# Attention softmax denominators: pair sums merged into quads by an accumulating DMA before the ones-matmul, with the sum, reciprocal and store steps moved later

A Trainium2 kernel in raw Bass, reviewed for correctness before it was run.

## The reference

~~~python
import numpy as np
import jax
import jax.numpy as jnp
def _softmax(x, axis=-1):
    return jax.nn.softmax(x, axis=axis)
def _gelu(x):
    return jax.nn.gelu(x, approximate=True)
def _silu(x):
    return jax.nn.silu(x)
def _sigmoid(x):
    return jax.nn.sigmoid(x)
def _layernorm(x, axis=-1, eps=1e-05):
    m = jnp.mean(x, axis=axis, keepdims=True)
    v = jnp.var(x, axis=axis, keepdims=True)
    return (x - m) / jnp.sqrt(v + eps)
def _scatter_add(tgt, idx, src, axis=0):
    return tgt.at[idx].add(src)
def _segment_sum(src, seg, n):
    return jax.ops.segment_sum(src, seg, n)
kernel_name = 'mk_seq_preln_d1_jaxref_r2_cea20f'
def setup_inputs(seed: int=0):
    np.random.seed(seed)
    _w = jnp.asarray
    def _L0_attn_setup():
        import jax, jax.numpy as jnp
        import numpy as np
        import math
        D_MODEL = 512
        N_HEADS = 16
        HEAD_DIM = D_MODEL // N_HEADS
        BAND_RADIUS = 2
        BAND_VAL = 0.1
        def _band_mask(S, dtype):
            i = jnp.arange(S)
            band = (jnp.abs(i[:, None] - i[None, :]) <= BAND_RADIUS).astype(dtype) * BAND_VAL
            return band[None, None, :, :]
        key = jax.random.key(seed)
        ks = jax.random.split(key, 12)
        B, S = (4, 1024)
        scale = 1.0 / math.sqrt(D_MODEL)
        inp = {'x': jax.random.normal(ks[0], (B, S, D_MODEL), dtype=jnp.float32), 'ocr_context': jax.random.normal(ks[1], (B, S, D_MODEL), dtype=jnp.float32), 'Wq': jax.random.normal(ks[2], (D_MODEL, D_MODEL), dtype=jnp.float32) * scale, 'bq': jnp.zeros((D_MODEL,), dtype=jnp.float32), 'Wk': jax.random.normal(ks[3], (D_MODEL, D_MODEL), dtype=jnp.float32) * scale, 'bk': jnp.zeros((D_MODEL,), dtype=jnp.float32), 'Wv': jax.random.normal(ks[4], (D_MODEL, D_MODEL), dtype=jnp.float32) * scale, 'bv': jnp.zeros((D_MODEL,), dtype=jnp.float32), 'Wo': jax.random.normal(ks[5], (D_MODEL, D_MODEL), dtype=jnp.float32) * scale, 'bo': jnp.zeros((D_MODEL,), dtype=jnp.float32), 'ocr_bias': jax.random.normal(ks[6], (D_MODEL,), dtype=jnp.float32)}
        return inp
    _L0_attn_in = _L0_attn_setup()
    def _L0_ffn_setup():
        import jax, jax.numpy as jnp
        import numpy as np
        BLOCK_SIZE = 32
        FP6_E2M3_MAX = 7.5
        def _build_fp6_e2m3_grid():
            vals = set()
            for bits in range(64):
                s = bits >> 5 & 1
                e = bits >> 3 & 3
                m = bits & 7
                v = m / 8.0 if e == 0 else (1.0 + m / 8.0) * 2.0 ** (e - 1)
                vals.add(-v if s else v)
            return np.array(sorted(vals), dtype=np.float32)
        _GRID = jnp.asarray(_build_fp6_e2m3_grid())
        def _nearest_on_grid(x, grid):
            idx = jnp.clip(jnp.searchsorted(grid, x), 0, grid.shape[0] - 1)
            idx_lo = jnp.maximum(idx - 1, 0)
            v_hi = grid[idx]
            v_lo = grid[idx_lo]
            return jnp.where(jnp.abs(x - v_lo) <= jnp.abs(x - v_hi), v_lo, v_hi)
        def _mx_quantize(t, eps=1e-30):
            rows, K = t.shape
            blocks = t.reshape(rows, K // BLOCK_SIZE, BLOCK_SIZE)
            scales = jnp.maximum(jnp.max(jnp.abs(blocks), axis=-1) / FP6_E2M3_MAX, eps)
            q = _nearest_on_grid(blocks / scales[..., None], _GRID)
            return (q, scales)
        key = jax.random.key(seed)
        k1, k2, k3 = jax.random.split(key, 3)
        x = jax.random.normal(k1, (8, 4096, 512), dtype=jnp.float32)
        weight = jax.random.normal(k2, (512, 512), dtype=jnp.float32) * 0.02
        bias = jax.random.normal(k3, (512,), dtype=jnp.float32) * 0.02
        return {'x': x, 'weight': weight, 'bias': bias}
    _L0_ffn_in = _L0_ffn_setup()
    _d = {'L0_attn_x': _L0_attn_in['x'], 'L0_attn_ocr_context': _L0_attn_in['ocr_context'], 'L0_attn_Wq': _L0_attn_in['Wq'], 'L0_attn_bq': _L0_attn_in['bq'], 'L0_attn_Wk': _L0_attn_in['Wk'], 'L0_attn_bk': _L0_attn_in['bk'], 'L0_attn_Wv': _L0_attn_in['Wv'], 'L0_attn_bv': _L0_attn_in['bv'], 'L0_attn_Wo': _L0_attn_in['Wo'], 'L0_attn_bo': _L0_attn_in['bo'], 'L0_attn_ocr_bias': _L0_attn_in['ocr_bias'], 'L0_ffn_weight': _L0_ffn_in['weight'], 'L0_ffn_bias': _L0_ffn_in['bias']}
    _x0 = _d['L0_attn_x']
    _d['L0_attn_x'] = jax.random.normal(jax.random.fold_in(jax.random.key(seed), 1), (4, 2048, 512), dtype=_x0.dtype)
    del _x0
    return _d
def reference(L0_attn_x, L0_attn_ocr_context, L0_attn_Wq, L0_attn_bq, L0_attn_Wk, L0_attn_bk, L0_attn_Wv, L0_attn_bv, L0_attn_Wo, L0_attn_bo, L0_attn_ocr_bias, L0_ffn_weight, L0_ffn_bias):
    def _L0_attn_ref(x, ocr_context, Wq, bq, Wk, bk, Wv, bv, Wo, bo, ocr_bias):
        import jax, jax.numpy as jnp
        import numpy as np
        import math
        D_MODEL = 512
        N_HEADS = 16
        HEAD_DIM = D_MODEL // N_HEADS
        BAND_RADIUS = 2
        BAND_VAL = 0.1
        def _band_mask(S, dtype):
            i = jnp.arange(S)
            band = (jnp.abs(i[:, None] - i[None, :]) <= BAND_RADIUS).astype(dtype) * BAND_VAL
            return band[None, None, :, :]
        B, S, _ = x.shape
        q = x @ Wq.T + bq + ocr_bias
        k = x @ Wk.T + bk
        v = x @ Wv.T + bv
        q = q.reshape(B, S, N_HEADS, HEAD_DIM).transpose(0, 2, 1, 3)
        k = k.reshape(B, S, N_HEADS, HEAD_DIM).transpose(0, 2, 1, 3)
        v = v.reshape(B, S, N_HEADS, HEAD_DIM).transpose(0, 2, 1, 3)
        scores = jnp.einsum('bhsd,bhtd->bhst', q, k) / math.sqrt(HEAD_DIM)
        scores = scores + _band_mask(S, scores.dtype)
        attn = jax.nn.softmax(scores, axis=-1)
        out = jnp.einsum('bhst,bhtd->bhsd', attn, v)
        out = out.transpose(0, 2, 1, 3).reshape(B, S, D_MODEL)
        return out @ Wo.T + bo
    def _L0_ffn_ref(x, weight, bias):
        import jax, jax.numpy as jnp
        import numpy as np
        BLOCK_SIZE = 32
        FP6_E2M3_MAX = 7.5
        def _build_fp6_e2m3_grid():
            vals = set()
            for bits in range(64):
                s = bits >> 5 & 1
                e = bits >> 3 & 3
                m = bits & 7
                v = m / 8.0 if e == 0 else (1.0 + m / 8.0) * 2.0 ** (e - 1)
                vals.add(-v if s else v)
            return np.array(sorted(vals), dtype=np.float32)
        _GRID = jnp.asarray(_build_fp6_e2m3_grid())
        def _nearest_on_grid(x, grid):
            idx = jnp.clip(jnp.searchsorted(grid, x), 0, grid.shape[0] - 1)
            idx_lo = jnp.maximum(idx - 1, 0)
            v_hi = grid[idx]
            v_lo = grid[idx_lo]
            return jnp.where(jnp.abs(x - v_lo) <= jnp.abs(x - v_hi), v_lo, v_hi)
        def _mx_quantize(t, eps=1e-30):
            rows, K = t.shape
            blocks = t.reshape(rows, K // BLOCK_SIZE, BLOCK_SIZE)
            scales = jnp.maximum(jnp.max(jnp.abs(blocks), axis=-1) / FP6_E2M3_MAX, eps)
            q = _nearest_on_grid(blocks / scales[..., None], _GRID)
            return (q, scales)
        batch_shape = x.shape[:-1]
        in_features = x.shape[-1]
        x2 = x.astype(jnp.float32).reshape(-1, in_features)
        w2 = weight.astype(jnp.float32)
        xq, xs = _mx_quantize(x2)
        wq, ws = _mx_quantize(w2)
        xd = (xq * xs[..., None]).reshape(x2.shape)
        wd = (wq * ws[..., None]).reshape(w2.shape)
        out = xd @ wd.T + bias
        return out.reshape(*batch_shape, -1)
    x = L0_attn_x
    x = x + _L0_attn_ref(_layernorm(x, axis=-1), L0_attn_ocr_context, L0_attn_Wq, L0_attn_bq, L0_attn_Wk, L0_attn_bk, L0_attn_Wv, L0_attn_bv, L0_attn_Wo, L0_attn_bo, L0_attn_ocr_bias)
    x = x + _L0_ffn_ref(_layernorm(x, axis=-1), L0_ffn_weight, L0_ffn_bias)
    return x
_drawn_inputs = setup_inputs
def setup_inputs(seed=0):
    import zlib
    import numpy as np
    out = dict(_drawn_inputs(seed))
    spreads = {'L0_attn_bq': (0.0, 0.753),
     'L0_attn_bk': (0.0, 0.8),
     'L0_attn_bv': (0.0, 0.1),
     'L0_attn_bo': (0.0, 0.1)}
    factors = {'L0_ffn_bias': 3.17}
    for name, (base, spread) in spreads.items():
        noise = np.random.default_rng([zlib.crc32(name.encode()), seed]).standard_normal(out[name].shape)
        drawn = base * np.exp(spread * noise) if base else spread * noise
        out[name] = jnp.asarray(drawn.astype(out[name].dtype))
    for name, factor in factors.items():
        out[name] = (out[name] * factor).astype(out[name].dtype)
    return out
~~~

## The kernel before

This version passed the check below.

Parts that the change does not touch are left out, as marked.

~~~python
import itertools
import math
from contextlib import ExitStack
import concourse.bass as bass
from concourse import mybir
F32 = mybir.dt.float32
F32R = mybir.dt.float32r
I32 = mybir.dt.int32
ALU = mybir.AluOpType
ACT = mybir.ActivationFunctionType
AX = mybir.AxisListType
P = 128
D = 512
KB = D // P
B, S = 4, 2048
CH = 512
TT = CH // P
NCH = B * S // CH
QC = S // CH
HD = 32
HG = 4
NHG = D // (HG * HD)
NG = NHG * B
KT = S // P
SCALE = 1.0 / math.sqrt(HD)
BAND_R, BAND_V = 2, 0.1
EPS = 1e-5
FP6_MAX, QBLK, Q_EPS = 7.5, 32, 1e-30
NB = D // QBLK
def at_least(eng, sem, value):
    if isinstance(value, int) and value <= 0:
        return
# ... lines 33 to 35 left out
def build(nc, x, wq, wk, wv, wo, bq, bk, bv, bo, ocr_bias, ffn_w, ffn_b, out):
    x_ch = x.rearrange("(c t p) d -> c p t d", t=TT, p=P)
    out_ch = out.rearrange("(c t p) d -> c p t d", t=TT, p=P)
    def dram(name, shape):
        return nc.dram_tensor(name, shape, F32, kind="Internal").ap()
# ... lines 41 to 47 left out
    with ctx:
        def sem(name):
            return ctx.enter_context(nc.semaphore(name))
        ident = ctx.enter_context(nc.sbuf_tensor("ident", [P, P], F32))
        band_f = ctx.enter_context(nc.sbuf_tensor("band_f", [P, P + 2 * BAND_R], F32))
# ... lines 53 to 56 left out
def ln_variance(nc, v, done, count, stats, mom):
    v.wait_ge(done, count)
    nc.vector.tensor_tensor(mom[:, 0, :], stats[:, :, 1], stats[:, :, 4], ALU.add).then_inc(done, 1)
    nc.vector.tensor_tensor(mom[:, 1, :], stats[:, :, 1], stats[:, :, 4], ALU.subtract).then_inc(done, 1)
    nc.vector.tensor_tensor(mom[:, 2, :], stats[:, :, 2], stats[:, :, 5], ALU.add).then_inc(done, 1)
    v.wait_ge(done, count + 3)
    nc.vector.tensor_scalar(mom[:, 0, :], mom[:, 0, :], 0.5, None, ALU.mult).then_inc(done, 1)
    nc.vector.tensor_tensor(mom[:, 1, :], mom[:, 1, :], mom[:, 1, :], ALU.mult).then_inc(done, 1)
    v.wait_ge(done, count + 5)
    nc.vector.scalar_tensor_tensor(out=mom[:, 3, :], in0=mom[:, 1, :], scalar=D / 4.0, in1=mom[:, 2, :],
                                   op0=ALU.mult, op1=ALU.add).then_inc(done, 1)
LN_STEPS = TT + 6
def project(nc, sem, ident, band_f, x_ch, wq, wk, wv, bq, bk, bv, ocr_bias,
# ... lines 70 to 78 left out
    NP = 3 * KB
    RING = 4
    ctx = ExitStack()
    with ctx:
        def sb(name, shape, dt=F32):
            return ctx.enter_context(nc.sbuf_tensor(name, shape, dt))
# ... lines 85 to 94 left out
        ps_t = ctx.enter_context(nc.psum_tensor("ps_t", [P, KB, CH], F32))
        ps_p = ctx.enter_context(nc.psum_tensor("ps_p", [P, RING, CH], F32))
        block = ctx.enter_context(nc.Block())
        @block.gpsimd
        def _(pool):
            nc.gpsimd.memset(ident[:], 0.0).then_inc(consts, 1)
            nc.gpsimd.memset(band_f[:], math.exp(BAND_V)).then_inc(consts, 1)
            nc.gpsimd.memset(eps[:], EPS).then_inc(consts, 1)
            pool.wait_ge(consts, 3)
            nc.gpsimd.affine_select(out=ident[:], in_=ident[:], compare_op=ALU.not_equal, fill=1.0, base=0,
                                    pattern=[[-1, P]], channel_multiplier=1).then_inc(consts, 1)
            nc.gpsimd.affine_select(out=band_f[:], in_=band_f[:], compare_op=ALU.is_ge, fill=1.0, base=0,
                                    pattern=[[1, P + 2 * BAND_R]], channel_multiplier=-1).then_inc(consts, 1)
            pool.wait_ge(consts, 5)
            nc.gpsimd.affine_select(out=band_f[:], in_=band_f[:], compare_op=ALU.is_ge, fill=1.0, base=2 * BAND_R,
                                    pattern=[[-1, P + 2 * BAND_R]], channel_multiplier=1).then_inc(consts, 1)
        @block.sync
        def _(sp):
# ... lines 113 to 123 left out
            def chunk(c, more):
                for n in range(2 * NHG):
                    if n == 2 * NHG - 2 and more:
                        load_x(c + 2)
                    hi_d, lo_d = (q_hi_d, q_lo_d) if n < NHG else (k_hi_d, k_lo_d)
# ... lines 129 to 144 left out
        def _(v):
# ... lines 146 to 151 left out
            def normalise(c):
                v.wait_ge(std_ready, c + 1)
                nc.vector.reciprocal(rstd[:], std[:]).then_inc(rstd_ready, 1)
                at_least(v, turned, KB * c)
                v.wait_ge(rstd_ready, c + 1)
                for t in range(TT):
# ... lines 158 to 162 left out
            def chunk(c, more, split_w=lambda n: None):
# ... lines 164 to 168 left out
                for n in range(2 * NHG):
                    if n in (1, 5):
                        split_w(n // 4 + 1)
                    if n == 2 and more:
                        moments(c + 1)
                    if n == 4 and more:
                        normalise(c + 1)
                    v.wait_ge(part_hi, 2 * NHG * c + n + 1)
                    nc.vector.scalar_tensor_tensor(
                        out=s_lo[:, n % RING], in0=ps_p[:, n % RING], scalar=bias[:, n // NHG, n % NHG:n % NHG + 1],
                        in1=f32(s_hi[:, n % RING]), op0=ALU.add, op1=ALU.subtract).then_inc(bank_free, 1)
                at_least(v, v_out, 16 * NHG * c)
                for t in range(TT):
                    v.wait_ge(proj_done, NP * c + 2 * NHG + t + 1)
                    nc.vector.tensor_tensor(v_st[:, t, :], ps_p[:, t, :], bv_row[:], ALU.add).then_inc(bank_free, 1)
            moments(0)
            normalise(0)
            v.wait_ge(b_loaded, 16 * 4)
            nc.vector.tensor_tensor(bias[:, 0, :], bias[:, 0, :], bias[:, 2, :], ALU.add).then_inc(bias_ready, 1)
            chunk(0, True, split_w)
            with v.Fori(1, NCH - 1) as c:
                chunk(c, True)
            chunk(NCH - 1, False)
        @block.scalar
        def _(act):
            def std_of(c):
                act.wait_ge(ln_steps, LN_STEPS * c + LN_STEPS)
                nc.scalar.activation(std[:], mom[:, 3, :], ACT.Sqrt, bias=eps[:], scale=1.0 / D).then_inc(std_ready, 1)
            def split_w(n):
                act.wait_ge(w_loaded[n], 16)
                nc.scalar.activation(w_hi[:, n], w_raw[:, n], ACT.Copy).then_inc(w_hi_done, 1)
            def chunk(c, more, split_w=lambda n: None):
                split_w(0)
                for k in range(KB):
                    act.wait_ge(turned, KB * c + k + 1)
                    if k == 0:
                        at_least(act, proj_done, NP * c)
                    nc.scalar.activation(x_hi[:, k, :], ps_t[:, k, :], ACT.Copy).then_inc(xt_hi, 1)
                for n in range(2 * NHG):
                    if n in (1, 5):
                        split_w(n // 4 + 1)
                    if n == 3 and more:
                        std_of(c + 1)
                    act.wait_ge(proj_done, NP * c + n + 1)
                    at_least(act, part_out[n % RING], 64 * c + 32 * (n // RING))
                    nc.scalar.activation(s_hi[:, n % RING], ps_p[:, n % RING], ACT.Identity,
                                         bias=bias[:, n // NHG, n % NHG:n % NHG + 1]).then_inc(part_hi, 1)
            act.wait_ge(consts, 6)
            std_of(0)
            act.wait_ge(bias_ready, 1)
            chunk(0, True, split_w)
            with act.Fori(1, NCH - 1) as c:
                chunk(c, True)
            chunk(NCH - 1, False)
        @block.tensor
        def _(pe):
            pe.wait_ge(consts, 6)
            with pe.Fori(0, NCH) as c:
                pe.wait_ge(xhat_ready, TT * c + TT)
                for k in range(KB):
                    for t in range(TT):
                        last = nc.tensor.transpose(ps_t[:, k, t * P:(t + 1) * P], xhat[:, t, k * P:(k + 1) * P], ident[:])
                    last.then_inc(turned, 1)
                for n in range(NP):
                    if n % 4 == 0:
                        pe.wait_ge(w_split, n // 4 + 1)
                    pe.wait_ge(bank_free, NP * c + n + 1)
                    for k in range(KB):
                        if n == 0:
                            pe.wait_ge(xt_lo, KB * c + k + 1)
                        if n < 2 * NHG:
                            w, cols = n // NHG, slice(n % NHG * P, n % NHG * P + P)
                            terms = ((w_hi[:, w, k, cols], x_hi[:, k, :]), (w_hi[:, w, k, cols], x_lo[:, k, :]),
                                     (w_lo[:, w, k, cols], x_hi[:, k, :]))
                        else:
                            toks = slice(n % TT * P, n % TT * P + P)
                            terms = ((x_hi[:, k, toks], w_hi[:, 2, k, :]), (x_hi[:, k, toks], w_lo[:, 2, k, :]),
                                     (x_lo[:, k, toks], w_hi[:, 2, k, :]))
                        for j, (lhs, rhs) in enumerate(terms):
                            last = nc.tensor.matmul(ps_p[:, n % RING], lhs, rhs, start=(k == 0 and j == 0),
                                                    stop=(k == KB - 1 and j == 2))
                    last.then_inc(proj_done, 1)
def attend(nc, sem, ident, band_f, q_hi_d, q_lo_d, k_hi_d, k_lo_d, v_d, o_d, sum_d, rec_d):
    NU = NG * QC
    ST = NU * KT
    NM = ST // 2
    LEAD = 4
    ROWS = 3 * HD
    RING_S, RING_M = 3, 3
    MAXES = HG * TT * QC
    TURN_AFTER = 8
    SLOTS = 8
    PAIRS = KT // 2
    PAIR_RING = 4
    NDEN = HG * CH // P
    q_loaded = [sem(f"q_loaded{i}") for i in range(QC)]
    k_loaded = [sem(f"k_loaded{i}") for i in range(QC)]
    v_loaded = [sem(f"v_loaded{i}") for i in range(QC)]
    ones_set, max_scored, max_taken, max_row, shift_loaded = (
        sem("ones_set"), sem("max_scored"), sem("max_taken"), sem("max_row"), sem("shift_loaded"))
    scored, p_ready, banded, paired = sem("scored"), sem("p_ready"), sem("banded"), sem("paired")
    pv_done, sum_done, o_copied, sum_copied, o_out, sum_out = (
        sem("pv_done"), sem("sum_done"), sem("o_copied"), sem("sum_copied"), sem("o_out"), sem("sum_out"))
    den_loaded, den_inverted, rec_out = sem("den_loaded"), sem("den_inverted"), sem("rec_out")
    def near(s):
        u, kt = s // KT % QC, s % KT
        first, last = kt * P - BAND_R - u * CH, kt * P + P + BAND_R - u * CH
        a, b = max(first, 0), min(last, CH)
        return (a, b, a - first) if a < b else None
    bands_to = list(itertools.accumulate(int(near(s) is not None) for s in range(ST)))
    def max_seq(unit, j):
        return MAXES * unit + j + (unit - 1 + (j >= TURN_AFTER) if unit else 0)
    def turn_seq(unit):
        return MAXES * (unit + 1) + unit + (TURN_AFTER if unit < NU - 1 else 0)
    def max_at(s, m):
        at = HG * (s + KT + LEAD) + m
        return at // MAXES, at % MAXES
    ctx = ExitStack()
    with ctx:
        def sb(name, shape, dt=F32):
            return ctx.enter_context(nc.sbuf_tensor(name, shape, dt))
        q_st = sb("q_st", [P, QC, HG, CH], F32R)
        k_st = sb("k_st", [P, 2, QC, HG, CH], F32R)
        v_sb = sb("v_sb", [P, KT, P])
        p_sb = sb("p_sb", [P, SLOTS, HG, CH])
        pair = sb("pair", [P, PAIR_RING, HG, CH])
        ones = sb("ones", [P, HD])
        o_st, sum_st = sb("o_st", [P, CH]), sb("sum_st", [P, CH])
        den, rec = sb("den", [P, NDEN]), sb("rec", [P, NDEN])
# ... lines 298 to 300 left out
        ps_s = ctx.enter_context(nc.psum_tensor("ps_s", [P, RING_S, CH], F32))
        ps_m = ctx.enter_context(nc.psum_tensor("ps_m", [P, RING_M, CH], F32))
        ps_o = ctx.enter_context(nc.psum_tensor("ps_o", [P, CH], F32))
        ps_d = ctx.enter_context(nc.psum_tensor("ps_d", [P, CH], F32))
        block = ctx.enter_context(nc.Block())
        @block.sync
        def _(sp):
            def load_q(g, u):
                for r, part in enumerate((q_hi_d, q_hi_d, q_lo_d)):
                    sp.dma_start(f32(q_st[r * HD:(r + 1) * HD, u]),
                                 part[QC * g + u].rearrange("(h d) t -> d h t", d=HD)).then_inc(q_loaded[u], 16)
            def load_k(g, u):
                for r, part in enumerate((k_hi_d, k_lo_d, k_hi_d)):
                    sp.dma_start(f32(k_st[r * HD:(r + 1) * HD, g % 2, u]),
                                 part[QC * g + u].rearrange("(h d) t -> d h t", d=HD)).then_inc(k_loaded[u], 16)
            def load_v(g, u):
                sp.dma_start(v_sb[:, u * TT:(u + 1) * TT, :],
# ... lines 318 to 322 left out
            def spread(unit_d):
                return unit_d.rearrange("h t -> (h t)").rearrange("(p n) -> p n", n=NDEN)
            def store_o(unit):
                sp.wait_ge(o_copied, unit + 1)
                sp.dma_start(o_d[unit], o_st[:]).then_inc(o_out, 16)
            def store_sum(unit):
                sp.wait_ge(sum_copied, unit + 1)
                sp.dma_start(sum_d[unit], sum_st[::HD, :]).then_inc(sum_out, 16)
            def load_den(unit):
                sp.wait_ge(sum_out, 16 * (unit + 1))
                sp.dma_start(den[:], spread(sum_d[unit])).then_inc(den_loaded, 16)
            def store_rec(unit):
                sp.wait_ge(den_inverted, unit + 1)
                sp.dma_start(spread(rec_d[unit]), rec[:]).then_inc(rec_out, 16)
            for u in range(QC):
                load_q(0, u)
                load_k(0, u)
            for u in range(QC):
                load_v(0, u)
            put_shift(0)
            for unit in range(NU + 1):
                g, u = unit // QC, unit % QC
                for kt in range(KT):
                    s = KT * unit + kt
                    if unit > 0:
                        if kt == 2:
                            store_o(unit - 1)
                        if kt == 4:
                            store_sum(unit - 1)
                        if kt == 6:
                            load_den(unit - 1)
                        if kt == 9:
                            store_rec(unit - 1)
                    if unit == NU:
                        continue
                    if 0 < g and u == 0 and kt == 3:
                        sp.wait_ge(pv_done, KT * unit)
                        load_v(g, QC - 1)
                    if g + 1 < NG:
                        if kt == 1 and u > 0:
                            sp.wait_ge(scored, HG * (s - 1))
                            load_q(g + 1, u - 1)
                        if kt in (5, 8) and u < 2:
                            sp.wait_ge(scored, HG * KT * QC * g)
                            load_k(g + 1, 2 * u + (kt == 8))
                        if u == QC - 1 and kt in (7, 11, 15):
                            n = (kt - 7) // 4
                            sp.wait_ge(pv_done, KT * unit + TT * (n + 1))
                            load_v(g + 1, n)
                    if 0 < g and u == 0 and kt == 1:
                        sp.wait_ge(scored, HG * (s - 1))
                        load_q(g, QC - 1)
                    if kt == KT - 2 and unit + 1 < NU:
                        put_shift(unit + 1)
            sp.wait_ge(o_out, 16 * NU)
            sp.wait_ge(sum_out, 16 * NU)
            sp.wait_ge(rec_out, 16 * NU)
        @block.tensor
        def _(pe):
            def maximum(unit, j):
                g, u = unit // QC, unit % QC
                n, h, t = j // (HG * TT), j // TT % HG, j % TT
                if j == 0:
                    pe.wait_ge(q_loaded[u], 48 * (g + 1))
                if u == 0 and j % (HG * TT) == 0:
                    pe.wait_ge(k_loaded[n], 48 * (g + 1))
                seq = max_seq(unit, j)
                at_least(pe, max_taken, seq - RING_M + 1)
                nc.tensor.matmul(ps_m[:, seq % RING_M, :], q_st[0:ROWS, u, h, t * P:(t + 1) * P],
                                 k_st[0:ROWS, g % 2, n, h, :], start=True, stop=True).then_inc(max_scored, 1)
            def turn(unit):
                seq = turn_seq(unit)
                pe.wait_ge(max_taken, seq - RING_M + 1)
                pe.wait_ge(max_row, unit + 1)
                nc.tensor.transpose(ps_m[0:HG * TT, seq % RING_M, 0:P], neg_max[:], ident[:]).then_inc(max_scored, 1)
            def ahead(unit, j):
                if unit < NU:
                    maximum(unit, j)
                if j == TURN_AFTER - 1 and unit <= NU:
                    turn(unit - 1)
            def score(s, h):
                unit, kt = s // KT, s % KT
                if h == 0 and kt == 0:
                    pe.wait_ge(shift_loaded, 16 * (unit + 1))
                at_least(pe, p_ready, HG * s + h - RING_S + 1)
                nc.tensor.matmul(ps_s[:, (HG * s + h) % RING_S, :],
                                 k_st[0:ROWS + 1, unit // QC % 2, kt // TT, h, kt % TT * P:(kt % TT + 1) * P],
                                 q_st[0:ROWS + 1, unit % QC, h, :], start=True, stop=True).then_inc(scored, 1)
            def weigh(s):
                unit, kt = s // KT, s % KT
                if kt == 0:
                    at_least(pe, o_copied, unit)
                if unit % QC == 0 and kt % TT == 0:
                    pe.wait_ge(v_loaded[kt // TT], 16 * (unit // QC + 1))
                pe.wait_ge(p_ready, HG * (s + 1))
                if near(s):
                    pe.wait_ge(banded, bands_to[s])
                for h in range(HG):
                    last = nc.tensor.matmul(ps_o[h * HD:(h + 1) * HD, :], v_sb[:, kt, h * HD:(h + 1) * HD],
                                            p_sb[:, s % SLOTS, h, :], start=(kt == 0), stop=(kt == KT - 1))
                last.then_inc(pv_done, 1)
            def add_keys(m):
                unit, n = m // PAIRS, m % PAIRS
                if n == 0:
                    at_least(pe, sum_copied, unit)
                pe.wait_ge(paired, HG * (m + 1))
                for h in range(HG):
                    last = nc.tensor.matmul(ps_d[h * HD:(h + 1) * HD, :], ones[:], pair[:, m % PAIR_RING, h, :],
                                            start=(n == 0), stop=(n == PAIRS - 1))
                last.then_inc(sum_done, 1)
            pe.wait_ge(ones_set, 3)
            for j in range(MAXES):
                maximum(0, j)
            for j in range(HG * LEAD):
                ahead(1, j)
            for s in range(ST + 4):
                if s < ST:
                    for h in range(HG):
                        score(s, h)
                        ahead(*max_at(s, h))
                if 2 <= s < ST + 2:
                    weigh(s - 2)
                if s >= 4 and s % 2 == 1:
                    add_keys(s // 2 - 2)
        @block.scalar
        def _(act):
            def copy_o(unit):
                act.wait_ge(pv_done, KT * (unit + 1))
                at_least(act, o_out, 16 * unit)
                nc.scalar.activation(o_st[:], ps_o[:], ACT.Copy).then_inc(o_copied, 1)
            def copy_sum(unit):
                act.wait_ge(sum_done, PAIRS * (unit + 1))
                at_least(act, sum_out, 16 * unit)
                nc.scalar.activation(sum_st[:], ps_d[:], ACT.Copy).then_inc(sum_copied, 1)
            for s in range(ST):
                unit, kt = s // KT, s % KT
                if kt == 2 and unit > 0:
                    copy_o(unit - 1)
                if kt == 4 and unit > 0:
                    copy_sum(unit - 1)
                if s >= SLOTS:
                    act.wait_ge(pv_done, s - SLOTS + 1)
                    act.wait_ge(paired, HG * ((s - SLOTS) // 2 + 1))
                for h in range(HG):
                    act.wait_ge(scored, HG * s + h + 1)
                    nc.scalar.activation(p_sb[:, s % SLOTS, h, :], ps_s[:, (HG * s + h) % RING_S, :], ACT.Exp,
                                         scale=SCALE).then_inc(p_ready, 1)
            copy_o(NU - 1)
            copy_sum(NU - 1)
        @block.vector
        def _(v):
            def take(unit, j):
                seq = max_seq(unit, j)
                n, col = j // (HG * TT), j % (HG * TT)
                v.wait_ge(max_scored, seq + 1)
                nc.vector.tensor_reduce(part_max[:, unit % 2, col, n:n + 1], ps_m[:, seq % RING_M, :], AX.X,
                                        ALU.max).then_inc(max_taken, 1)
            def rows(unit):
                v.wait_ge(max_taken, max_seq(unit, MAXES - 1) + 1)
                nc.vector.tensor_reduce(neg_max[:], part_max[:, unit % 2], AX.X, ALU.max, negate=True).then_inc(max_row, 1)
            def turn(unit):
                v.wait_ge(max_scored, turn_seq(unit) + 1)
                at_least(v, shift_loaded, 16 * unit)
                nc.vector.tensor_copy(shift[:], ps_m[0:HG * TT, turn_seq(unit) % RING_M, 0:P]).then_inc(max_taken, 1)
            def ahead(unit, j):
                if unit < NU:
                    take(unit, j)
                if j == 0 and unit <= NU:
                    rows(unit - 1)
                if j == TURN_AFTER - 1 and unit <= NU:
                    turn(unit - 1)
            def spread_band(s):
                if not near(s):
                    return
                q0, q1, f0 = near(s)
                v.wait_ge(p_ready, HG * (s + 1))
                view = p_sb[:, s % SLOTS, :, q0:q1]
                factor = band_f[:, f0:f0 + q1 - q0].unsqueeze(1).to_broadcast([P, HG, q1 - q0])
                nc.vector.tensor_tensor(view, view, factor, ALU.mult).then_inc(banded, 1)
            def invert(unit):
                v.wait_ge(den_loaded, 16 * (unit + 1))
                at_least(v, rec_out, 16 * unit)
                nc.vector.reciprocal(rec[:], den[:]).then_inc(den_inverted, 1)
            nc.vector.memset(ones[:], 1.0).then_inc(ones_set, 1)
            for j in range(MAXES):
                take(0, j)
            for j in range(HG * LEAD):
                ahead(1, j)
            for m in range(NM):
                if m > 0:
                    spread_band(2 * m - 1)
                for s in (2 * m, 2 * m + 1):
                    for h in range(HG):
                        ahead(*max_at(s, h))
                spread_band(2 * m)
                if m % PAIRS == 4 and m > PAIRS:
                    invert(m // PAIRS - 1)
            spread_band(2 * NM - 1)
            invert(NU - 1)
        @block.gpsimd
        def _(pool):
            for i in range(2):
                nc.gpsimd.memset(f32(k_st[ROWS:ROWS + 1, i]), 1.0).then_inc(ones_set, 1)
            for m in range(NM):
                s = 2 * m
                pool.wait_ge(p_ready, HG * (s + 2))
                if near(s) or near(s + 1):
                    pool.wait_ge(banded, bands_to[s + 1])
                at_least(pool, sum_done, m - PAIR_RING + 1)
                for h in range(HG):
                    nc.gpsimd.tensor_tensor(pair[:, m % PAIR_RING, h, :], p_sb[:, s % SLOTS, h, :],
                                            p_sb[:, (s + 1) % SLOTS, h, :], ALU.add).then_inc(paired, 1)
def finish(nc, sem, ident, x_ch, wo, bo, ffn_w, ffn_b, o_d, rec_d, out_ch):
    RING = 4
    w_in, w_hi_done, w_split = sem("w_in"), sem("wo_hi_done"), sem("wo_split")
    o_loaded, x2_loaded, rec_loaded = sem("o_loaded"), sem("x2_loaded"), sem("rec_loaded")
    o_scaled, o_hi_done, o_split, xb_ready, x1_ready, x1b_ready = (
        sem("o_scaled"), sem("o_hi_done"), sem("o_split"), sem("xb_ready"), sem("x1_ready"), sem("x1b_ready"))
    proj2_done, ffn_done, bank2_free = sem("proj2_done"), sem("ffn_done"), sem("bank2_free")
    ln2_steps, std2_ready, rstd2_ready, y_ready = sem("ln2_steps"), sem("std2_ready"), sem("rstd2_ready"), sem("y_ready")
    quant, xd_ready, turned2, t_hi_done, t_lo_done = (
        sem("quant"), sem("xd_ready"), sem("turned2"), sem("t_hi_done"), sem("t_lo_done"))
    out_ready, out_done = sem("out_ready"), sem("out_done")
    QS = TT + 6
    ctx = ExitStack()
    with ctx:
        def sb(name, shape, dt=F32):
            return ctx.enter_context(nc.sbuf_tensor(name, shape, dt))
        wo_raw = sb("wo_raw", [P, KB, D])
        wo_hi, wo_lo = sb("wo_hi", [P, KB, D], F32R), sb("wo_lo", [P, KB, D], F32R)
        wd_hi, wd_lo = sb("wd_hi", [P, KB, D], F32R), sb("wd_lo", [P, KB, D], F32R)
        bo_row, fb_row, eps2 = sb("bo_row", [P, D]), sb("fb_row", [P, D]), sb("eps2", [P, 1])
        o_raw, o_rec = sb("o_raw", [P, NHG, CH]), sb("o_rec", [P, NHG, CH])
        o_hi, o_lo = sb("o_hi", [P, NHG, CH], F32R), sb("o_lo", [P, NHG, CH], F32R)
        xin, xb = sb("xin2", [P, TT, D]), sb("xb", [P, TT, D])
        x1, x1b = sb("x1", [P, TT, D]), sb("x1b", [P, TT, D])
        y, ys, mag = sb("y", [P, TT, D]), sb("ys", [P, TT, D]), sb("mag", [P, TT, D])
        xd = sb("xd", [P, TT, D])
        peak, qs, qr = sb("peak", [P, TT, NB]), sb("qs", [P, TT, NB]), sb("qr", [P, TT, NB])
        stats, mom = sb("stats2", [P, TT, 6]), sb("mom2", [P, 4, TT])
# ... lines 563 to 565 left out
        ps_t = ctx.enter_context(nc.psum_tensor("ps_t2", [P, KB, CH], F32))
        ps_r = ctx.enter_context(nc.psum_tensor("ps_r", [P, RING, CH], F32))
# ... lines 568 to 571 left out
        def _(sp):
# ... lines 573 to 576 left out
            def load_o(c):
                at_least(sp, o_scaled, NHG * c)
                for g in range(NHG):
                    sp.dma_start(o_rec[:, g, :],
                                 rec_d[g * NCH + c].unsqueeze(1).to_broadcast([HG, HD, CH])).then_inc(rec_loaded, 16)
                at_least(sp, o_split, c)
                sp.dma_start(o_raw[:], o_by_chunk[c]).then_inc(o_loaded, 16)
            def load_x(c):
                at_least(sp, xb_ready, c)
                sp.dma_start(xin[:], x_ch[c]).then_inc(x2_loaded, 16)
            def store(c):
# ... lines 588 to 600 left out
        @block.gpsimd
        def _(pool):
            nc.gpsimd.memset(eps2[:], EPS).then_inc(w_in, 16)
            def scale_o(c):
                pool.wait_ge(rec_loaded, 16 * NHG * (c + 1))
                pool.wait_ge(o_loaded, 16 * (c + 1))
                for g in range(NHG):
                    nc.gpsimd.tensor_tensor(o_raw[:, g, :], o_raw[:, g, :], o_rec[:, g, :], ALU.mult).then_inc(o_scaled, 1)
            def split_o(c):
                pool.wait_ge(o_hi_done, c + 1)
                nc.gpsimd.tensor_tensor(o_lo[:], o_raw[:], f32(o_hi[:]), ALU.subtract).then_inc(o_split, 1)
                pool.wait_ge(x2_loaded, 16 * (c + 1))
                at_least(pool, x1_ready, TT * c)
                nc.gpsimd.tensor_tensor(xb[:], xin[:], bo_row[:].unsqueeze(1).to_broadcast([P, TT, D]),
                                        ALU.add).then_inc(xb_ready, 1)
            def add_bias(c):
                for t in range(TT):
                    pool.wait_ge(x1_ready, TT * c + t + 1)
                    if not isinstance(c, int) or c > 0:
                        pool.wait_ge(out_ready, TT * (c - 1) + t + 1)
                    nc.gpsimd.tensor_tensor(x1b[:, t, :], x1[:, t, :], fb_row[:], ALU.add).then_inc(x1b_ready, 1)
            pool.wait_ge(w_in, 80)
            scale_o(0)
            split_o(0)
# ... lines 625 to 627 left out
            scale_o(2)
            with pool.Fori(1, NCH - 2) as c:
                split_o(c + 1)
                add_bias(c)
# ... lines 632 to 635 left out
        @block.scalar
        def _(act):
            def split_o(c):
                act.wait_ge(o_scaled, NHG * c + NHG)
                at_least(act, proj2_done, TT * c)
                nc.scalar.activation(o_hi[:], o_raw[:], ACT.Copy).then_inc(o_hi_done, 1)
            def turned_hi(n, hi):
                for k in range(KB):
                    act.wait_ge(turned2, KB * n + k + 1)
                    if k == 0 and (not isinstance(n, int) or n > 1):
                        act.wait_ge(ffn_done, TT * (n - 1))
                    nc.scalar.activation(hi[:, k, :], ps_t[:, k, :], ACT.Copy).then_inc(t_hi_done, 1)
            def normalise(c):
                act.wait_ge(ln2_steps, LN_STEPS * c + LN_STEPS)
                nc.scalar.activation(std[:], mom[:, 3, :], ACT.Sqrt, bias=eps2[:], scale=1.0 / D).then_inc(std2_ready, 1)
                act.wait_ge(rstd2_ready, 2 * c + 2)
                act.wait_ge(quant, QS * (c + 1))
                for t in range(TT):
                    nc.scalar.activation(y[:, t, :], x1[:, t, :], ACT.Identity, bias=nmr[:, t:t + 1],
                                         scale=rstd[:, t:t + 1]).then_inc(y_ready, 1)
            act.wait_ge(w_in, 80)
            nc.scalar.activation(wo_hi[:], wo_raw[:], ACT.Copy).then_inc(w_hi_done, 1)
            split_o(0)
            turned_hi(0, wd_hi)
            split_o(1)
            normalise(0)
            with act.Fori(0, NCH - 2) as c:
                turned_hi(c + 1, t_hi)
                split_o(c + 2)
# ... lines 665 to 669 left out
        def _(v):
            def quantise(n, between):
# ... lines 672 to 692 left out
                v.wait_ge(quant, QS * n + TT + 5)
                nc.vector.tensor_tensor(ys[:], ys[:], mag[:], ALU.add).then_inc(quant, 1)
                v.wait_ge(quant, QS * n + TT + 6)
                nc.vector.tensor_tensor(ys[:], ys[:], mag[:], ALU.subtract).then_inc(xd_ready, 1)
# ... lines 697 to 704 left out
            def residual(c, tiles):
                for t in tiles:
# ... lines 707 to 711 left out
                    v.wait_ge(proj2_done, TT * c + t + 1)
                    nc.vector.tensor_tensor(x1[:, t, :], ps_r[:, t, :], xb[:, t, :], ALU.add).then_inc(x1_ready, 1)
                    v.wait_ge(x1_ready, TT * c + t + 1)
                    nc.vector.bn_stats(stats[:, t, :], x1[:, t, :]).then_inc(ln2_steps, 1)
# ... lines 716 to 723 left out
            def last_sum(c, t):
# ... lines 725 to 727 left out
                v.wait_ge(ffn_done, TT * c + t + 1)
                nc.vector.tensor_tensor(res[:, t, :], ps_r[:, t, :], x1b[:, t, :], ALU.add).then_inc(out_ready, 1)
            v.wait_ge(w_in, 80)
            v.wait_ge(w_hi_done, 1)
# ... lines 732 to 751 left out
        def _(pe):
            def out_proj(c):
                for t in range(TT):
# ... lines 755 to 760 left out
                    for k in range(NHG):
# ... lines 762 to 764 left out
                        for j, (lhs, rhs) in enumerate(terms):
                            last = nc.tensor.matmul(ps_r[:, t, :], lhs, rhs, start=(k == 0 and j == 0),
                                                    stop=(k == NHG - 1 and j == 2))
                    last.then_inc(proj2_done, 1)
            def turn(n):
                pe.wait_ge(xd_ready, 2 * n + 2)
                for k in range(KB):
                    for t in range(TT):
                        last = nc.tensor.transpose(ps_t[:, k, t * P:(t + 1) * P], xd[:, t, k * P:(k + 1) * P], ident[:])
                    last.then_inc(turned2, 1)
            def linear(c):
                for t in range(TT):
# ... lines 777 to 781 left out
                    for k in range(KB):
# ... lines 783 to 787 left out
                        for j, (lhs, rhs) in enumerate(terms):
                            last = nc.tensor.matmul(ps_r[:, t, :], lhs, rhs, start=(k == 0 and j == 0),
                                                    stop=(k == KB - 1 and j == 2))
                    last.then_inc(ffn_done, 1)
            pe.wait_ge(w_split, 1)
            out_proj(0)
# ... lines 794 to 803 left out
def kernel(L0_attn_x, L0_attn_ocr_context, L0_attn_Wq, L0_attn_bq, L0_attn_Wk, L0_attn_bk, L0_attn_Wv,
# ... lines 805 to 819 left out
    aps = {n: nc.dram_tensor(f"in_{n}", a.shape, mybir.dt.from_np(a.dtype), kind="ExternalInput").ap()
           for n, a in layout.items()}
    out = nc.dram_tensor("out_y", (B * S, D), F32, kind="ExternalOutput").ap()
# ... lines 823 to 826 left out
~~~

## The change

The change halves the TensorE work for the softmax denominators in `attend`. GpSimd still adds two probability tiles into a `pair` slot, and after every odd pair an accumulating DMA adds that slot onto its even neighbour. One ones-matmul group per four key tiles then replaces one per two. `add_keys` runs later to hide the DMA's latency, and `copy_sum`, `store_sum`, `load_den`, `invert` and `store_rec` move later in the unit to match.

~~~diff
--- before.py
+++ after.py
@@ -258,16 +258,19 @@
     MAXES = HG * TT * QC
     TURN_AFTER = 8
     SLOTS = 8
     PAIRS = KT // 2
+    QUADS = PAIRS // 2
+    SUM_LAG = 8
     PAIR_RING = 4
     NDEN = HG * CH // P
     q_loaded = [sem(f"q_loaded{i}") for i in range(QC)]
     k_loaded = [sem(f"k_loaded{i}") for i in range(QC)]
     v_loaded = [sem(f"v_loaded{i}") for i in range(QC)]
     ones_set, max_scored, max_taken, max_row, shift_loaded = (
         sem("ones_set"), sem("max_scored"), sem("max_taken"), sem("max_row"), sem("shift_loaded"))
-    scored, p_ready, banded, paired = sem("scored"), sem("p_ready"), sem("banded"), sem("paired")
+    scored, p_ready, banded, paired, merged = (
+        sem("scored"), sem("p_ready"), sem("banded"), sem("paired"), sem("merged"))
     pv_done, sum_done, o_copied, sum_copied, o_out, sum_out = (
         sem("pv_done"), sem("sum_done"), sem("o_copied"), sem("sum_copied"), sem("o_out"), sem("sum_out"))
     den_loaded, den_inverted, rec_out = sem("den_loaded"), sem("den_inverted"), sem("rec_out")
     def near(s):
@@ -346,13 +349,13 @@
                     s = KT * unit + kt
                     if unit > 0:
                         if kt == 2:
                             store_o(unit - 1)
-                        if kt == 4:
+                        if kt == 9:
                             store_sum(unit - 1)
-                        if kt == 6:
+                        if kt == 11:
                             load_den(unit - 1)
-                        if kt == 9:
+                        if kt == 14:
                             store_rec(unit - 1)
                     if unit == NU:
                         continue
                     if 0 < g and u == 0 and kt == 3:
@@ -420,46 +423,46 @@
                 for h in range(HG):
                     last = nc.tensor.matmul(ps_o[h * HD:(h + 1) * HD, :], v_sb[:, kt, h * HD:(h + 1) * HD],
                                             p_sb[:, s % SLOTS, h, :], start=(kt == 0), stop=(kt == KT - 1))
                 last.then_inc(pv_done, 1)
-            def add_keys(m):
-                unit, n = m // PAIRS, m % PAIRS
+            def add_keys(quad):
+                unit, n = quad // QUADS, quad % QUADS
                 if n == 0:
                     at_least(pe, sum_copied, unit)
-                pe.wait_ge(paired, HG * (m + 1))
+                pe.wait_ge(merged, 16 * (quad + 1))
                 for h in range(HG):
-                    last = nc.tensor.matmul(ps_d[h * HD:(h + 1) * HD, :], ones[:], pair[:, m % PAIR_RING, h, :],
-                                            start=(n == 0), stop=(n == PAIRS - 1))
+                    last = nc.tensor.matmul(ps_d[h * HD:(h + 1) * HD, :], ones[:], pair[:, 2 * quad % PAIR_RING, h, :],
+                                            start=(n == 0), stop=(n == QUADS - 1))
                 last.then_inc(sum_done, 1)
             pe.wait_ge(ones_set, 3)
             for j in range(MAXES):
                 maximum(0, j)
             for j in range(HG * LEAD):
                 ahead(1, j)
-            for s in range(ST + 4):
+            for s in range(ST + SUM_LAG):
                 if s < ST:
                     for h in range(HG):
                         score(s, h)
                         ahead(*max_at(s, h))
                 if 2 <= s < ST + 2:
                     weigh(s - 2)
-                if s >= 4 and s % 2 == 1:
-                    add_keys(s // 2 - 2)
+                if s >= SUM_LAG and s % 4 == 3:
+                    add_keys((s - SUM_LAG) // 4)
         @block.scalar
         def _(act):
             def copy_o(unit):
                 act.wait_ge(pv_done, KT * (unit + 1))
                 at_least(act, o_out, 16 * unit)
                 nc.scalar.activation(o_st[:], ps_o[:], ACT.Copy).then_inc(o_copied, 1)
             def copy_sum(unit):
-                act.wait_ge(sum_done, PAIRS * (unit + 1))
+                act.wait_ge(sum_done, QUADS * (unit + 1))
                 at_least(act, sum_out, 16 * unit)
                 nc.scalar.activation(sum_st[:], ps_d[:], ACT.Copy).then_inc(sum_copied, 1)
             for s in range(ST):
                 unit, kt = s // KT, s % KT
                 if kt == 2 and unit > 0:
                     copy_o(unit - 1)
-                if kt == 4 and unit > 0:
+                if kt == 9 and unit > 0:
                     copy_sum(unit - 1)
                 if s >= SLOTS:
                     act.wait_ge(pv_done, s - SLOTS + 1)
                     act.wait_ge(paired, HG * ((s - SLOTS) // 2 + 1))
@@ -514,9 +517,9 @@
                 for s in (2 * m, 2 * m + 1):
                     for h in range(HG):
                         ahead(*max_at(s, h))
                 spread_band(2 * m)
-                if m % PAIRS == 4 and m > PAIRS:
+                if m % PAIRS == 6 and m > PAIRS:
                     invert(m // PAIRS - 1)
             spread_band(2 * NM - 1)
             invert(NU - 1)
         @block.gpsimd
@@ -527,12 +530,16 @@
                 s = 2 * m
                 pool.wait_ge(p_ready, HG * (s + 2))
                 if near(s) or near(s + 1):
                     pool.wait_ge(banded, bands_to[s + 1])
-                at_least(pool, sum_done, m - PAIR_RING + 1)
+                at_least(pool, sum_done, (m - PAIR_RING) // 2 + 1)
                 for h in range(HG):
                     nc.gpsimd.tensor_tensor(pair[:, m % PAIR_RING, h, :], p_sb[:, s % SLOTS, h, :],
                                             p_sb[:, (s + 1) % SLOTS, h, :], ALU.add).then_inc(paired, 1)
+                if m % 2 == 1:
+                    pool.wait_ge(paired, HG * (m + 1))
+                    pool.dma_start(pair[:, (m - 1) % PAIR_RING], pair[:, m % PAIR_RING],
+                                   accum_op=ALU.add).then_inc(merged, 16)
 def finish(nc, sem, ident, x_ch, wo, bo, ffn_w, ffn_b, o_d, rec_d, out_ch):
     RING = 4
     w_in, w_hi_done, w_split = sem("w_in"), sem("wo_hi_done"), sem("wo_split")
     o_loaded, x2_loaded, rec_loaded = sem("o_loaded"), sem("x2_loaded"), sem("rec_loaded")
~~~

## The check

The check is the build for the chip, then a run in the instruction-level simulator with its race detector on. The run must end, and the outputs must be finite and agree with the reference within bounds. The ways it can end:

A. it passes
B. a data race: two accesses to the same memory (SBUF, PSUM or DRAM) that nothing orders, a PSUM bank conflict among them
C. a semaphore race: a wait that different increments can meet, or an increment or clear that is not ordered with a wait and can change what the wait sees
D. deadlock or hang: instructions wait on each other for ever, whether the build finds the cycle, the simulator stops, or the run times out
E. NaN or inf turns up in an output or on the way
F. wrong values: finite, but they differ from the reference by more than the check allows
G. a read of memory that was never written or still holds another tile's data, or an access out of bounds
H. the build refuses the kernel: no space, an operand or instruction that the hardware rules do not allow, or a check of the builder such as low-precision accumulation
I. the chip stops the program with an error

## The review, before the run

**Step counts.** NU = 64, KT = 16, ST = 1024, so there are 512 pairs and 256 quads. `if s >= SUM_LAG and s % 4 == 3` fires at s = 11, 15, …, 1031, which gives quads 0 to 255. `copy_sum` waits for `QUADS * (unit + 1)`, ending at 256. Start and stop flags cover four quads per unit. These counts are right.

**Slot reuse in `pair`.** Pair m waits `sum_done >= (m - PAIR_RING) // 2 + 1`.
- For m = 2q+4 and m = 2q+5 this is q+1, so quad q has been consumed before either of its slots is rewritten.
- For m < 4 the value is 0 or -1 and the wait is skipped, which is right.
- The DMA source and destination are covered by `pool.wait_ge(paired, HG * (m + 1))`.
- Neighbouring DMAs use disjoint slots, {0,1} and {2,3}.

All of this holds only if `merged` identifies which DMA finished.

**Semaphore `merged`.** This is the place that deserves the least trust. PE waits `merged >= 16 * (quad + 1)`, and every quad's DMA increments the same semaphore.
- DMA q+1 is issued at m = 2q+3, where `sum_done >= (2q-1)//2 + 1 = q`.
- That proves only that quad q-1 was consumed, hence that DMA q-1 landed. It says nothing about DMA q.
- The other gates on Pool are `p_ready >= HG*(4q+8)` and `banded`. ACT step 4q+7 does not depend on `merged`, because PE reaches `add_keys(q)` only at s = 4q+11.
- At the start, DMA 0 (m = 1) and DMA 1 (m = 3) are issued with the `sum_done` waits skipped altogether.

Two DMAs can therefore be outstanding on one semaphore while PE waits for the first. With q = 0, increments of DMA 1 can help bring `merged` to 16 before DMA 0 has landed. PE would then read slot 0 unmerged, and Pool could rewrite slot 1 under DMA 0's read.

The Trainium skill's page on DMA says that DMAs on one queue have no completion order. It also says that two in flight on one semaphore can satisfy a wait early, and it asks for one semaphore per in-flight slot.

The rest of the kernel keeps that rule where the code is visible. `q_loaded`, `k_loaded`, `v_loaded` and `part_out` are lists. `o_out`, `sum_out`, `den_loaded` and `rec_out` have one transfer outstanding at a time. Typical timing would probably finish DMA q before q+1, but no instruction enforces it.

**Deadlock.**
- ACT step 4q+16 needs pair 2q+4, which needs `add_keys(q)` at PE iteration 4q+11. That needs only earlier pairs.
- `copy_sum(unit-1)` before ACT step 16·unit+9 needs the quad added at PE iteration 16·unit+7, which needs only exps already issued.
- `add_keys(4·unit)` at iteration 16·unit+11 comes after that copy.
- `invert` at m % 8 == 6 waits for a `load_den` whose chain starts at ACT step 16·unit+9.
- `store_rec` now precedes `put_shift(unit + 1)` at kt = 14, yet `invert` does not depend on the next unit's scores.

No cycle was found.

**Denominator buffers.**
- `ps_d` is guarded by `sum_done` and `sum_copied`.
- `sum_st` is guarded by `sum_out`.
- `den` is protected because `store_rec(unit-1)` waits `den_inverted` before SP reaches the next `load_den`.
- `rec` is guarded by `rec_out`.
- `invert` runs at m = 14, 22, …, 510 and once after the loop, 64 times in all.

**Build rules and numerics.**
- Accumulate is issued from GpSimd, the engine the Trainium skill's DMA page requires for it.
- Both operands are F32 `[P, HG, CH]`, with no cast.
- A row is 2048 elements, exactly the count limit that page gives for the accumulate unit, which leaves a small build risk.
- SBUF allocation is unchanged.
- Adding four F32 probabilities before the matmul is numerically harmless, and every pair slot is written before it is read.

Chances: A 0.20, B 0.08, C 0.61, D 0.03, E 0.01, F 0.02, G 0.01, H 0.04, I 0.00.

Forecast: C

## The result

The version failed with a semaphore race.

~~~text
SemaphoreRace: PE (I-2557) waits for semaphore $145 merged >= 16, which can be met by Pool (I-45880) (incremented it to 16) and also by Pool (I-45893) (incremented it to 32): on hardware the wait may pass after either.
~~~

## The repair

A later version passed the same check. Against the failing version:

~~~diff
--- before.py
+++ after.py
@@ -254,28 +254,28 @@
     NM = ST // 2
     LEAD = 4
     ROWS = 3 * HD
     RING_S, RING_M = 3, 3
     MAXES = HG * TT * QC
     TURN_AFTER = 8
     SLOTS = 8
     PAIRS = KT // 2
     QUADS = PAIRS // 2
-    SUM_LAG = 8
+    SUM_LAG = 9
     PAIR_RING = 4
     NDEN = HG * CH // P
     q_loaded = [sem(f"q_loaded{i}") for i in range(QC)]
     k_loaded = [sem(f"k_loaded{i}") for i in range(QC)]
     v_loaded = [sem(f"v_loaded{i}") for i in range(QC)]
     ones_set, max_scored, max_taken, max_row, shift_loaded = (
         sem("ones_set"), sem("max_scored"), sem("max_taken"), sem("max_row"), sem("shift_loaded"))
-    scored, p_ready, banded, paired, merged = (
-        sem("scored"), sem("p_ready"), sem("banded"), sem("paired"), sem("merged"))
+    scored, p_ready, banded, paired = sem("scored"), sem("p_ready"), sem("banded"), sem("paired")
+    merged = [sem(f"merged{i}") for i in range(2)]
     pv_done, sum_done, o_copied, sum_copied, o_out, sum_out = (
         sem("pv_done"), sem("sum_done"), sem("o_copied"), sem("sum_copied"), sem("o_out"), sem("sum_out"))
     den_loaded, den_inverted, rec_out = sem("den_loaded"), sem("den_inverted"), sem("rec_out")
     def near(s):
         u, kt = s // KT % QC, s % KT
         first, last = kt * P - BAND_R - u * CH, kt * P + P + BAND_R - u * CH
         a, b = max(first, 0), min(last, CH)
         return (a, b, a - first) if a < b else None
     bands_to = list(itertools.accumulate(int(near(s) is not None) for s in range(ST)))
@@ -344,23 +344,23 @@
                 load_v(0, u)
             put_shift(0)
             for unit in range(NU + 1):
                 g, u = unit // QC, unit % QC
                 for kt in range(KT):
                     s = KT * unit + kt
                     if unit > 0:
                         if kt == 2:
                             store_o(unit - 1)
+                        if kt == 7:
+                            store_sum(unit - 1)
                         if kt == 9:
-                            store_sum(unit - 1)
-                        if kt == 11:
                             load_den(unit - 1)
-                        if kt == 14:
+                        if kt == 12:
                             store_rec(unit - 1)
                     if unit == NU:
                         continue
                     if 0 < g and u == 0 and kt == 3:
                         sp.wait_ge(pv_done, KT * unit)
                         load_v(g, QC - 1)
                     if g + 1 < NG:
                         if kt == 1 and u > 0:
                             sp.wait_ge(scored, HG * (s - 1))
@@ -422,52 +422,52 @@
                     pe.wait_ge(banded, bands_to[s])
                 for h in range(HG):
                     last = nc.tensor.matmul(ps_o[h * HD:(h + 1) * HD, :], v_sb[:, kt, h * HD:(h + 1) * HD],
                                             p_sb[:, s % SLOTS, h, :], start=(kt == 0), stop=(kt == KT - 1))
                 last.then_inc(pv_done, 1)
             def add_keys(quad):
                 unit, n = quad // QUADS, quad % QUADS
                 if n == 0:
                     at_least(pe, sum_copied, unit)
-                pe.wait_ge(merged, 16 * (quad + 1))
+                pe.wait_ge(merged[quad % 2], 16 * (quad // 2 + 1))
                 for h in range(HG):
                     last = nc.tensor.matmul(ps_d[h * HD:(h + 1) * HD, :], ones[:], pair[:, 2 * quad % PAIR_RING, h, :],
                                             start=(n == 0), stop=(n == QUADS - 1))
                 last.then_inc(sum_done, 1)
             pe.wait_ge(ones_set, 3)
             for j in range(MAXES):
                 maximum(0, j)
             for j in range(HG * LEAD):
                 ahead(1, j)
-            for s in range(ST + SUM_LAG):
+            for s in range(ST + SUM_LAG - 3):
                 if s < ST:
                     for h in range(HG):
                         score(s, h)
                         ahead(*max_at(s, h))
                 if 2 <= s < ST + 2:
                     weigh(s - 2)
-                if s >= SUM_LAG and s % 4 == 3:
+                if s >= SUM_LAG and s % 4 == SUM_LAG % 4:
                     add_keys((s - SUM_LAG) // 4)
         @block.scalar
         def _(act):
             def copy_o(unit):
                 act.wait_ge(pv_done, KT * (unit + 1))
                 at_least(act, o_out, 16 * unit)
                 nc.scalar.activation(o_st[:], ps_o[:], ACT.Copy).then_inc(o_copied, 1)
             def copy_sum(unit):
                 act.wait_ge(sum_done, QUADS * (unit + 1))
                 at_least(act, sum_out, 16 * unit)
                 nc.scalar.activation(sum_st[:], ps_d[:], ACT.Copy).then_inc(sum_copied, 1)
             for s in range(ST):
                 unit, kt = s // KT, s % KT
                 if kt == 2 and unit > 0:
                     copy_o(unit - 1)
-                if kt == 9 and unit > 0:
+                if kt == 7 and unit > 0:
                     copy_sum(unit - 1)
                 if s >= SLOTS:
                     act.wait_ge(pv_done, s - SLOTS + 1)
                     act.wait_ge(paired, HG * ((s - SLOTS) // 2 + 1))
                 for h in range(HG):
                     act.wait_ge(scored, HG * s + h + 1)
                     nc.scalar.activation(p_sb[:, s % SLOTS, h, :], ps_s[:, (HG * s + h) % RING_S, :], ACT.Exp,
                                          scale=SCALE).then_inc(p_ready, 1)
             copy_o(NU - 1)
@@ -512,19 +512,19 @@
             for j in range(HG * LEAD):
                 ahead(1, j)
             for m in range(NM):
                 if m > 0:
                     spread_band(2 * m - 1)
                 for s in (2 * m, 2 * m + 1):
                     for h in range(HG):
                         ahead(*max_at(s, h))
                 spread_band(2 * m)
-                if m % PAIRS == 6 and m > PAIRS:
+                if m % PAIRS == 5 and m > PAIRS:
                     invert(m // PAIRS - 1)
             spread_band(2 * NM - 1)
             invert(NU - 1)
         @block.gpsimd
         def _(pool):
             for i in range(2):
                 nc.gpsimd.memset(f32(k_st[ROWS:ROWS + 1, i]), 1.0).then_inc(ones_set, 1)
             for m in range(NM):
                 s = 2 * m
@@ -532,19 +532,19 @@
                 if near(s) or near(s + 1):
                     pool.wait_ge(banded, bands_to[s + 1])
                 at_least(pool, sum_done, (m - PAIR_RING) // 2 + 1)
                 for h in range(HG):
                     nc.gpsimd.tensor_tensor(pair[:, m % PAIR_RING, h, :], p_sb[:, s % SLOTS, h, :],
                                             p_sb[:, (s + 1) % SLOTS, h, :], ALU.add).then_inc(paired, 1)
                 if m % 2 == 1:
                     pool.wait_ge(paired, HG * (m + 1))
                     pool.dma_start(pair[:, (m - 1) % PAIR_RING], pair[:, m % PAIR_RING],
-                                   accum_op=ALU.add).then_inc(merged, 16)
+                                   accum_op=ALU.add).then_inc(merged[m // 2 % 2], 16)
 def finish(nc, sem, ident, x_ch, wo, bo, ffn_w, ffn_b, o_d, rec_d, out_ch):
     RING = 4
     w_in, w_hi_done, w_split = sem("w_in"), sem("wo_hi_done"), sem("wo_split")
     o_loaded, x2_loaded, rec_loaded = sem("o_loaded"), sem("x2_loaded"), sem("rec_loaded")
     o_scaled, o_hi_done, o_split, xb_ready, x1_ready, x1b_ready = (
         sem("o_scaled"), sem("o_hi_done"), sem("o_split"), sem("xb_ready"), sem("x1_ready"), sem("x1b_ready"))
     proj2_done, ffn_done, bank2_free = sem("proj2_done"), sem("ffn_done"), sem("bank2_free")
     ln2_steps, std2_ready, rstd2_ready, y_ready = sem("ln2_steps"), sem("std2_ready"), sem("rstd2_ready"), sem("y_ready")
     quant, xd_ready, turned2, t_hi_done, t_lo_done = (
~~~

## Which parts matter

Each of these was run through the same check:

- only the part of the repair at lines 263 to 263 (from `SUM_LAG = 8`) of the failing version: failed with a semaphore race, as before
- only the part of the repair at lines 441 to 448 (from `for s in range(ST + SUM_LAG):`) of the failing version: failed with a semaphore race ("SemaphoreRace: Pool (I-45893) increments semaphore 145:merged from 16 to 32 and is not ordered after PE (I-2493)'s wait for it >= 16, which can be met by Pool (I-45880) (incremented it to 16) and also by this update: on hardware the wait may pass after either.")
- only the part of the repair at lines 464 to 464 (from `if kt == 9 and unit > 0:`) of the failing version: failed with a semaphore race, as before
- the repair without its part at lines 263 to 263 (from `SUM_LAG = 8`) of the failing version: passed the check
- the repair without its part at lines 441 to 448 (from `for s in range(ST + SUM_LAG):`) of the failing version: deadlocked ("DeadlockException: Deadlock detected! / simulate(): machine quiescent with 26 timeline(s) still parked — deadlock: /   core 0 I-26065: parked on SemWait { wait: SyncWait { sync_type: semaphore, id: 148, ant_name: Some("sum_done"), wait_mode: sem_ge_imm, wait_value: Some(4), wait_reg: None }, receive_overhead_ns: 8 }")
- the repair without its part at lines 464 to 464 (from `if kt == 9 and unit > 0:`) of the failing version: passed the check

## Why

**The fault.** One semaphore, `merged`, counts every accumulating DMA. Pool issues them with `accum_op=ALU.add).then_inc(merged, 16)`, and PE waits with `pe.wait_ge(merged, 16 * (quad + 1))`. Nothing makes DMA q+1 wait until PE's wait for DMA q has passed.

The line in which Pool itself waits for PE's `add_keys` is `at_least(pool, sum_done, (m - PAIR_RING) // 2 + 1)`. DMA q+1 belongs to m = 2q+3, where the value is q, so the quads up to q-1 are known to be consumed and quad q is not. For m = 0 to 3 the value is 0 or -1, and `at_least` returns at once.

**The message.** `>= 16` is quad 0's wait. The increments to 16 and to 32 are the DMAs of m = 1 and m = 3.

The instruction numbers agree:
- From I-45880 to I-45893 is 13. At m = 2 there are two waits (`p_ready`, and `banded` because s = 4 is near the band) and four adds. At m = 3 there are the `p_ready` wait, four adds, the `paired` wait and the DMA. No `sum_done` wait stands among them.
- In the run with only lines 441 to 448 changed, `add_keys(0)` moves from s = 11 to s = 8. PE's wait moves from I-2557 to I-2493, and counting the instructions of s = 9 to 11 gives those 64. The race stays: DMA 1 needs the scores of steps 0 to 7, and PE issues all of them before the wait in trip 8.

**What cures it.** The cure is `merged = [sem(f"merged{i}") for i in range(2)]`, with `merged[quad % 2], 16 * (quad // 2 + 1)` at the wait and `merged[m // 2 % 2]` at the increment.

The next DMA on quad q's semaphore is now that of quad q+2, at m = 2q+5. There the unchanged `sum_done` wait asks for q+1. `add_keys(q)` gives that increment after its own wait, so at most one DMA is outstanding per semaphore. This is a real ordering and does not merely silence the check.

**What is not part of the cure.** `SUM_LAG = 9` and the move of `copy_sum` to `kt == 7` can each be left out, and the check passes. Each alone still fails with a semaphore race.

By the counts below, lines 441 to 448 are needed because the repair also moves `copy_sum` earlier. Without them, `SUM_LAG = 9` with `s % 4 == 3` still fires at s = 11, 15, 19, 23, so quad 3 is added in PE's trip s = 23.
- In PE's code, `score(23, 3)` comes before that `add_keys(3)` and waits for `p_ready` >= 93.
- In ACT's code, `copy_sum(0)` comes before step 23's exponentials. Steps 0 to 22 give only 92.
- ACT waits for `sum_done` >= 4, which PE's `add_keys(3)` would give. PE waits for the 93rd `p_ready`, which ACT would give after `copy_sum(0)`.

The reported wait value 4 fits. The message names no engine, and Pool's wait at m = 10 has the same value. With the repair's condition quad 3 is added at s = 21, or at s = 20 if `SUM_LAG` stays 8, both before s = 23.

**Not settled.** The semaphore split with the failing version's schedule untouched was not run. By the counts above it should suffice: `add_keys(3)` at s = 23 comes before the copy at `kt == 9`, step 25. The new places of `store_sum`, `load_den`, `store_rec` and `invert` were not tested one by one.

## On a chip

It can do harm on a chip: PE could pass its wait before DMA q has fully landed and sum an unmerged or partly merged `pair` slot, which gives wrong denominators with no error. The Trainium skill's page "DMA: Bandwidth & Descriptors" says that completions of a second DMA on the same semaphore can fill the count early, and reports stale reads on trn2 from this. No chip run of this kernel is shown, so how often it would happen is open.

## The review in hindsight

The review was right and named both the semaphore and the kind of race. The deciding step was to work out the `sum_done` value at m = 2q+3, find q, and state that this "proves only that quad q-1 was consumed" and "says nothing about DMA q." Its clause "hence that DMA q-1 landed" goes too far: with one semaphore, PE's wait for DMA q-1 can pass early too. The review then took up Pool's other gates, `p_ready` and `banded`, instead of relying on DMA q usually finishing first.

Its start-up case, DMA 0 at m = 1 and DMA 1 at m = 3 with the `sum_done` waits skipped, is the pair that the tool reported. Its remedy, one semaphore per in-flight slot, is what the repair does. Its deadlock counts for the failing schedule fit what the runs show: `add_keys` in trip 16·unit+7 needs the copy to come later than `kt == 7`.

## What to carry to other kernels

When an operation inside a ring becomes a DMA, count how many can be outstanding before the consumer's wait for the oldest one has passed; here the ring of two merged slots allows two. Give each outstanding slot its own semaphore, and find the line that orders the next increment on it after the previous wait. Moving the wait in the schedule does not supply that order while the next increment needs only work that stands before the wait; here, moving it to s = 8 did not. When a consumer's copy is moved earlier, recheck that its producer's trip comes before the copy without needing work that stands after it.
